# A change to a kernel

A Trainium2 kernel in raw Bass. Each change is traced through the code before it is run; then its result is given, and at the end why.

## The inputs

From the reference program:

~~~python
kernel_name = 'mk_seq_postln_d1_jaxref_r8_07f90b'
~~~

The reference program's inputs, by name, type and shape:

~~~text
L0_attn_x: float32 [16, 256, 128]
L0_attn_Wq: float32 [128, 128]
L0_attn_Wk: float32 [128, 128]
L0_attn_Wv: float32 [128, 128]
L0_attn_Wo: float32 [128, 128]
L0_attn_W_gamma: float32 [2, 64]
L0_attn_b_gamma: float32 [2, 64]
L0_attn_W_lambda: float32 [2, 64]
L0_attn_b_lambda: float32 [2, 64]
L0_ffn_w_gate: float32 [352, 128]
L0_ffn_w_up: float32 [352, 128]
L0_ffn_w_down: float32 [128, 352]
~~~

## The kernel

This version passes the check below. Parts that the changes do not touch are left out, as marked.

~~~python
from contextlib import ExitStack
import concourse.bass as bass
from concourse import mybir
ALU = mybir.AluOpType
ACT = mybir.ActivationFunctionType
AX = mybir.AxisListType
F32 = mybir.dt.float32
I32 = mybir.dt.int32
BF16 = mybir.dt.bfloat16
P = 128
BATCH, T, D = 16, 256, 128
H, DK = 2, 64
FF = 352
BLK = 16
TILES = BATCH * T // P
GT = 4
GW = GT * P
GROUPS = TILES // GT
SEQ = GW // T
PT = 2
PAIRS = TILES // PT
CH = [(0, P), (P, P), (2 * P, FF - 2 * P)]
FB = FF // BLK
DB = D // BLK
HW = PT * FF
NW = HW + PT * D
HB = HW // BLK
NB = NW // BLK
LN_EPS = 1e-5
NORM_MAX = 1e12
LOG_GAIN = 2.0 ** 20
LOG_FLOOR = 2.0 ** -62
EXP_BITS = 0x7F800000
ROUND_GAIN = 1.5 * 2.0 ** 22
SIXTH = (1.0 + 2.0 ** -22) / 6.0
SCALE_MIN = 1e-12
STEP_BASE = 1.125 * 2.0 ** 22
STEP_GAIN = 0.18 ** 0.5 * 2.0 ** 11
ROOT_P = P ** -0.5
MID = P // 2 - 1
MARKS = 2 * GT
CUM_MAX = 76.0
SPAN_MAX = 64.0
PAIR_MAX = 75.0
GATE_MAX = 10.0
def postln_block(nc, xT_d, x_d, wqkv_d, wo_d, gates_d, wg_d, wu_d, wd_d, const_d, out_d):
    ctx = ExitStack()
    with ctx:
        def sb(name, shape, dt=F32):
            return ctx.enter_context(nc.sbuf_tensor(name, shape, dt))
        def sem(name):
            return ctx.enter_context(nc.semaphore(name))
# ... lines 53 to 62 left out
        half = sb("half", [P, GT])
        eps = sb("eps", [P, GT])
# ... lines 65 to 123 left out
        x_norm = sb("x_norm", [P, PT * D])
        x_step = sb("x_step", [P, PT * D], BF16)
        x_sum = sb("x_sum", [P, PT * D])
        h_step = sb("h_step", [P, PT, FF], BF16)
        h_magic = sb("h_magic", [P, PT, FF])
# ... lines 129 to 131 left out
        step_base = sb("step_base", [P, 1])
# ... lines 133 to 135 left out
        hqT = sb("hqT", [P, 2, PT, 3, P])
        res2 = sb("res2", [P, 2, PT, P + 2])
        squares = sb("squares", [P, PT, P])
        sum_sq = sb("sum_sq", [P, 2, PT])
        var_eps2 = sb("var_eps2", [P, PT])
        rstd2 = sb("rstd2", [P, 2, PT])
        shift2 = sb("shift2", [P, 2, PT])
        y_out = sb("y_out", [P, 2, PT, P])
        ps = ctx.enter_context(nc.psum_tensor("ps", [P, 8, 512], F32))
        ps_k, ps_q, ps_v = ps[:, 0, :], ps[:, 1, :], ps[:, 2, :]
# ... lines 146 to 150 left out
        ps_g = ps[:, 0:2, 0:FF]
        ps_up = [ps[:, 2:4, 0:FF], ps[:, 4:6, 0:FF]]
        ps_max = [ps[:, b, FF:FF + NB] for b in (2, 4)]
        ps_inv = [ps[:, b, FF + NB:FF + 2 * NB] for b in (2, 4)]
        ps_ht = ps[:, 6:8, 0:3 * P]
        ps_xt = ps[:, 6, 0:PT * P]
        ps_dn = ps[:, 7, 0:PT * (P + 2)].rearrange("p (t n) -> p t n", t=PT)
        names = """loaded_w loaded_wo loaded_c loaded_x0 loaded_x1 loaded_xr loaded_xtok loaded_ffn pads setup
            k_proj q_proj v_proj k_summed scored u_turned y_summed o_proj
# ... lines 160 to 164 left out
            x_turned x_copied gate_up siluted hidden amaxed scaled padded inverted
            x_normed h_normed x_stepped h_stepped h_based x_summed h_summed x_rounded h_rounded x_quantised h_quantised h_turned h_copied down
            res2_done squared2 eps2_added rstd2_done shift2_done normed2
            stored_a stored_b
            marked spanned reached gate_reached judged counted far_known
            slow_x slow_proj slow_sq slow_ss slow_log slow_rn slow_kn slow_exp slow_plus slow_inv slow_rho
            slow_wr slow_zero slow_sel slow_rows slow_in slow_state slow_prod slow_sum slow_y slow_out
            slow_res slow_stat slow_agg slow_eps slow_pow slow_shift slow_x1""".split()
        S = {n: sem(n) for n in names}
        first_run = {}
        def after(eng, name, count):
            if isinstance(count, int) and count <= 0:
                return
            eng.wait_ge(S[name], count + first_run.get(name, 0))
        def cols(buf, p):
            return buf[:, p, :]
        def blocks(ap):
            return ap.rearrange("p (b k) -> p b k", k=BLK)
        def tiles(ap):
            return ap.rearrange("p (t b) -> p t b", t=PT)
        def tile_blocks(ap):
            return ap.rearrange("p t (b k) -> p t b k", k=BLK)
        def over_tile_blocks(scales):
            n = scales.shape[-1] // PT
            return tiles(scales).unsqueeze(3).to_broadcast([P, PT, n, BLK])
        def over_blocks(scales):
            n = scales.shape[-1]
            return scales.unsqueeze(2).to_broadcast([P, n, BLK])
        def all_steps(eng, step, step2):
            for j in range(4):
                step(j, j % 2, j // 2)
            with eng.Fori(2, GROUPS // 2) as i:
                step(2 * i, 0, i)
                step(2 * i + 1, 1, i)
            step2(0, 0, 0)
            step(GROUPS, 0, GROUPS // 2)
            step(GROUPS + 1, 1, GROUPS // 2)
            step2(1, 1, 0)
            step(GROUPS + 2, 0, GROUPS // 2 + 1)
            ffn_steps(eng, step2, 2)
        def live(j, lag):
            return not isinstance(j, int) or lag <= j < GROUPS + lag
        def ffn_steps(eng, step, first=0):
            for j in range(first, 6):
                step(j, j % 2, j // 2)
            with eng.Fori(3, PAIRS // 2) as i:
                step(2 * i, 0, i)
                step(2 * i + 1, 1, i)
            for j in range(PAIRS, PAIRS + 5):
                step(j, j % 2, j // 2)
        def live2(j, lag):
            return not isinstance(j, int) or lag <= j < PAIRS + lag
        def batch(j):
            return (0 if live2(j, 2) else HW), (NW if live2(j, 0) else HW)
        def second_run(eng, step):
            first_run.update({"x_turned": PAIRS, "x_copied": PAIRS, "gate_up": 2 * PAIRS, "siluted": PAIRS,
                              "hidden": PAIRS, "amaxed": 2 * PAIRS, "scaled": PAIRS + 2, "padded": PAIRS + 2,
                              "inverted": PAIRS + 2, "x_normed": PAIRS, "h_normed": PAIRS, "x_stepped": PAIRS,
                              "h_stepped": PAIRS, "h_based": PAIRS, "x_summed": PAIRS, "h_summed": PAIRS,
                              "x_rounded": PAIRS, "h_rounded": PAIRS,
                              "x_quantised": PAIRS, "h_quantised": PAIRS, "h_turned": 2 * PAIRS,
                              "h_copied": 2 * PAIRS, "down": PAIRS,
                              "res2_done": PAIRS, "squared2": PAIRS,
                              "eps2_added": PAIRS, "rstd2_done": PAIRS, "shift2_done": PAIRS, "normed2": PAIRS,
                              "stored_a": 8 * PAIRS, "stored_b": 8 * PAIRS})
            ffn_steps(eng, step)
            first_run.clear()
        def if_too_far(eng):
            eng.wait_ge(S["far_known"], 1)
            return eng.If(eng.value_load(too_far[0:1, 0:1]) > 0)
        def rounding(j):
            return not isinstance(j, int) or 0 <= j < PAIRS + 2
        w_flat, wq_flat, wt_flat, wc_flat = (w[:, :, :].rearrange("p c k -> p (c k)") for w in (w_raw, w_q, w_t, w_c))
        block = ctx.enter_context(nc.Block())
        @block.sync
        def _(sp):
            sp.dma_start(wqkv[:, :, :], wqkv_d).then_inc(S["loaded_w"], 16)
            sp.dma_start(xT[:, 0, :], xT_d[:, 0:GW]).then_inc(S["loaded_x0"], 16)
            sp.dma_start(consts[:, :, :], const_d).then_inc(S["loaded_c"], 16)
            sp.dma_start(gates[:, :], gates_d).then_inc(S["loaded_w"], 16)
            sp.dma_start(xT[:, 1, :], xT_d[:, GW:2 * GW]).then_inc(S["loaded_x1"], 16)
            sp.dma_start(w_raw[:, 0:2, :], wg_d[0:2 * P, :].rearrange("(c p) k -> p c k", p=P)).then_inc(S["loaded_ffn"], 16)
            sp.dma_start(w_raw[:, 3:5, :], wu_d[0:2 * P, :].rearrange("(c p) k -> p c k", p=P)).then_inc(S["loaded_ffn"], 16)
            sp.wait_ge(S["pads"], 1)
            sp.dma_start(w_raw[0:CH[2][1], 2, :], wg_d[2 * P:FF, :]).then_inc(S["loaded_ffn"], 16)
            sp.dma_start(w_raw[0:CH[2][1], 5, :], wu_d[2 * P:FF, :]).then_inc(S["loaded_ffn"], 16)
            sp.dma_start(w_raw[:, 6:9, :].rearrange("p c k -> p (c k)")[:, 0:FF], wd_d).then_inc(S["loaded_ffn"], 16)
            sp.dma_start(xT[:, 2:GROUPS, :].rearrange("p g t -> p (g t)"), xT_d[:, 2 * GW:]).then_inc(S["loaded_xr"], 16)
            sp.dma_start(wo[:, :], wo_d).then_inc(S["loaded_wo"], 16)
            sp.dma_start(x[:, :, :], x_d.rearrange("(t p) d -> p t d", p=P)).then_inc(S["loaded_xtok"], 16)
            def step(j, p, i):
                if not live2(j, 5):
                    return
                g = j - 5
                after(sp, "normed2", g + 1)
                dst = out_d[bass.ts(g, PT * P), :].rearrange("(t p) d -> p t d", p=P)
                sp.dma_start(dst, y_out[:, p ^ 1]).then_inc(S[("stored_a", "stored_b")[p ^ 1]], 16)
            ffn_steps(sp, step)
            sp.wait_ge(S["stored_a"], 8 * PAIRS)
            sp.wait_ge(S["stored_b"], 8 * PAIRS)
            with if_too_far(sp):
                sp.dma_start(x[:, :, :], x_d.rearrange("(t p) d -> p t d", p=P)).then_inc(S["slow_x"], 16)
                second_run(sp, step)
                sp.wait_ge(S["stored_a"], 16 * PAIRS)
                sp.wait_ge(S["stored_b"], 16 * PAIRS)
        @block.tensor
        def _(pe):
            pe.wait_ge(S["loaded_w"], 32)
            pe.wait_ge(S["loaded_c"], 16)
            def scores(g, p, s):
                after(pe, "v_copied", g + 1)
                after(pe, "q_copied", g + 1)
                for hd in range(H):
                    n, rows = H * s + hd, slice(DK * hd, DK * hd + DK)
                    after(pe, "crossed", 4 * (g - 1) + n + 1)
                    pe.matmul(ps_a[n][:, 0:2 * P], v_sb[rows, p, s * T:s * T + P],
                              q_sb[rows, p, s * T:(s + 1) * T], start=True, stop=True)
                for hd in range(H):
                    n, rows = H * s + hd, slice(DK * hd, DK * hd + DK)
                    pe.matmul(ps_a[n][:, 2 * P:3 * P], v_sb[rows, p, s * T + P:(s + 1) * T],
                              q_sb[rows, p, s * T + P:(s + 1) * T], start=True, stop=True).then_inc(S["scored"], 1)
            def step(j, p, i):
                o = p ^ 1
                if live(j, 0):
                    g = j
                    if isinstance(j, int) and j < 3:
                        pe.wait_ge(S[("loaded_x0", "loaded_x1", "loaded_xr")[j]], 16)
                    rhs = xT[:, bass.ds(g, 1), :].rearrange("p g t -> p (g t)")
# ... lines 293 to 316 left out
                if live(j, 2):
                    g = j - 2
                    if isinstance(j, int) and j == 2:
                        pe.wait_ge(S["loaded_wo"], 16)
                    after(pe, "y_done", g + 1)
# ... lines 322 to 358 left out
            def step2(j, p, i):
# ... lines 360 to 368 left out
                def turn_x(g, q):
                    after(pe, "x_quantised", g + 1)
                    after(pe, "x_copied", g)
                    after(pe, "h_copied", 2 * (g - 4) + 1)
                    for t in range(PT):
                        mm = pe.transpose(ps_xt[:, t * P:(t + 1) * P], b_q[:, q, HW + t * P:HW + (t + 1) * P], ident)
                    mm.then_inc(S["x_turned"], 1)
                def turn_h(t):
                    for c, (at, rows) in enumerate(CH):
                        mm = pe.transpose(ps_ht[0:rows, t, c * P:(c + 1) * P],
                                          b_q[:, p, t * FF + at:t * FF + at + rows], ident)
                    mm.then_inc(S["h_turned"], 1)
                def up(t):
                    return pe.matmul(ps_up[o][:, t, :], xqT[:, o, t, :], wuT[:, :], start=True, stop=True)
# ... lines 383 to 404 left out
                if isinstance(j, int) and j == PAIRS + 2 and not first_run:
                    pe.wait_ge(S["judged"], 1)
                    pe.wait_ge(S["siluted"], PAIRS)
                    pe.matmul(ps_g[0:1, 0, 0:1], far[:, :], ones[:, 0:1], start=True, stop=True).then_inc(S["counted"], 1)
                if live2(j, 0) and not (isinstance(j, int) and j == 0):
                    turn_x(j, p)
                if live2(j, 4):
                    g = j - 4
                    after(pe, "h_copied", 2 * (g + 1))
                    for t in range(PT):
# ... lines 415 to 417 left out
                        mm = pe.matmul(ps_dn[:, t, 0:P], ident,
                                       x1[:, bass.ds(PT * g + t, 1), :].rearrange("p t d -> p (t d)"),
                                       start=False, stop=True, skip_group_check=True)
                    mm.then_inc(S["down"], 1)
            all_steps(pe, step, step2)
            with if_too_far(pe):
# ... lines 424 to 445 left out
        def _(act):
# ... lines 447 to 449 left out
            def cross(g, p, units):
                for n in units:
                    after(act, "masked", 4 * g + n + 1)
                    nc.scalar.copy(a_sb[:, p, n, 1, :], ps_a[n][:, P:2 * P]).then_inc(S["crossed"], 1)
            def step(j, p, i):
                o = p ^ 1
                if live(j, 1):
# ... lines 457 to 459 left out
                    nc.scalar.activation(e_lam[:, :], cols(kn, o), ACT.Exp, scale=gates[:, 0:1],
                                         bias=gates[:, 1:2]).then_inc(S["lam_exp"], 1)
                    after(act, "inv_done", g)
                    nc.scalar.activation(e_gam[:, :], cols(kn, o), ACT.Exp, scale=neg_gates[:, 2:3],
                                         bias=neg_gates[:, 3:4]).then_inc(S["gam_exp"], 1)
                if live(j, 2):
                    g = j - 2
                    after(act, "y_done", g - 1)
                    nc.scalar.activation(cols(fall, p), cent[:, :], ACT.Exp, scale=-1.0,
                                         bias=zero[:, 0:1]).then_inc(S["fall_done"], 1)
                if live(j, 1):
                    g = j - 1
                    after(act, "q_proj", g + 1)
                    after(act, "scored", 4 * (g - 1))
                    nc.scalar.copy(cols(q_sb, o), ps_q).then_inc(S["q_copied"], 1)
                if live(j, 1):
                    g = j - 1
                    after(act, "inv_done", g + 1)
                    after(act, "cum_done", g)
                    nc.scalar.activation(log_inv[:, :], inv_rho[:, :], ACT.Ln, bias=zero[:, 0:1]).then_inc(S["inv_logged"], 1)
                if live(j, 0):
                    after(act, "k_proj", j + 1)
                    after(act, "k_summed", j)
                    nc.scalar.activation(k_sq[:, :], ps_k, ACT.Square).then_inc(S["k_squared"], 1)
                if live(j, 1):
                    g = j - 1
                    after(act, "inv_logged", g + 1)
                    after(act, "written", g)
                    nc.scalar.activation(rho[:, :], log_inv[:, :], ACT.Exp, scale=-1.0,
                                         bias=zero[:, 0:1]).then_inc(S["rho_done"], 1)
                    after(act, "centred", g + 1)
                    after(act, "u_grown", g)
                    nc.scalar.activation(grow[:, :], cent[:, :], ACT.Exp, bias=zero[:, 0:1]).then_inc(S["grow_done"], 1)
                    after(act, "gapped", g + 1)
                    after(act, "u_moved", g)
                    nc.scalar.activation(anchor[:, :], gap[:, :], ACT.Exp, bias=zero[:, 0:1]).then_inc(S["anchored"], 1)
                    after(act, "y_summed", g - 1)
                    cross(g, o, (0, 1))
                if live(j, 0):
                    g = j
                    after(act, "k_summed", g + 1)
                    nc.scalar.activation(ss_log[:, :], ps_ss, ACT.Ln, scale=LOG_GAIN,
                                         bias=log_floor[:, 0:1]).then_inc(S["ss_logged"], 1)
                    after(act, "ss_logged", g + 1)
                    after(act, "k_normed", g)
                    nc.scalar.activation(k_rn[:, :], ss_log[:, :], ACT.Exp, scale=-0.5,
                                         bias=norm_bias[:, 0:1]).then_inc(S["k_rnormed"], 1)
                if live(j, 1):
                    cross(j - 1, o, (2, 3))
                if live(j, 1):
                    g = j - 1
                    after(act, "y_summed", g - 1)
                    for s in range(SEQ):
                        after(act, "u_turned", 2 * g + s + 1)
                        nc.scalar.copy(uT[:, o, s].rearrange("p b t -> p (b t)"), ps_u[s]).then_inc(S["u_copied"], 1)
                if isinstance(j, int) and j == GROUPS:
                    act.wait_ge(S["w_turned"], 1)
                    nc.scalar.copy(wgT[:, :], ps[:, 0, 0:FF]).then_inc(S["w_copied"], 1)
                    nc.scalar.copy(wuT[:, :], ps[:, 1, 0:FF]).then_inc(S["w_copied"], 1)
                    act.wait_ge(S["w_turned"], 2)
                    nc.scalar.copy(wdT[:, 0:2, 0:P], ps[:, 5, 0:2 * P].rearrange("p (c n) -> p c n", c=2))
                    nc.scalar.copy(wdT[0:CH[2][1], 2, 0:P], ps[0:CH[2][1], 5, 2 * P:3 * P]).then_inc(S["w_copied"], 1)
            def step2(j, p, i):
                o = p ^ 1
                def copy_x(g, q):
                    after(act, "x_turned", g + 1)
                    after(act, "gate_up", 2 * (g - 1))
                    nc.scalar.copy(xqT[:, q].rearrange("p t k -> p (t k)"), ps_xt).then_inc(S["x_copied"], 1)
                if isinstance(j, int) and j == 1:
                    copy_x(0, 0)
                if live2(j, 1):
                    g = j - 1
                    after(act, "gate_up", 2 * g + 1)
                    after(act, "hidden", g - 1)
                    nc.scalar.activation(silu[:, o], ps_g, ACT.Silu).then_inc(S["siluted"], 1)
                if live2(j, 4):
                    g = j - 4
                    after(act, "h_turned", 2 * g + 1)
                    after(act, "down", g - 1)
                    nc.scalar.copy(hqT[:, p, 0].rearrange("p c k -> p (c k)"), ps_ht[:, 0, :]).then_inc(S["h_copied"], 1)
                if live2(j, 0):
                    after(act, "x_normed", j + 1)
                    after(act, "x_rounded", j)
                    nc.scalar.activation(x_step[:, :], x_norm[:, :], ACT.Square, scale=STEP_GAIN).then_inc(S["x_stepped"], 1)
                if live2(j, 4):
                    g = j - 4
                    after(act, "h_turned", 2 * g + 2)
                    after(act, "down", g - 1)
                    nc.scalar.copy(hqT[:, p, 1].rearrange("p c k -> p (c k)"), ps_ht[:, 1, :]).then_inc(S["h_copied"], 1)
                if live2(j, 2):
                    g = j - 2
                    after(act, "h_normed", g + 1)
                    after(act, "h_based", g)
                    nc.scalar.activation(h_step[:, :, :], ps_up[p], ACT.Square, scale=STEP_GAIN).then_inc(S["h_stepped"], 1)
                    after(act, "h_stepped", g + 1)
                    after(act, "h_rounded", g)
                    nc.scalar.activation(h_magic[:, :, :], h_step[:, :, :], ACT.Identity,
                                         bias=step_base[:, 0:1]).then_inc(S["h_based"], 1)
                if live2(j, 0) and not (isinstance(j, int) and j == 0):
                    copy_x(j, p)
                if live2(j, 4):
                    g = j - 4
                    after(act, "down", g + 1)
                    after(act, "normed2", g - 1)
                    nc.scalar.copy(res2[:, p], ps_dn).then_inc(S["res2_done"], 1)
                    after(act, "res2_done", g + 1)
                    for t in range(PT):
                        sq = nc.scalar.activation(squares[:, t, :], res2[:, p, t, 0:P], ACT.Square, scale=ROOT_P,
                                                  bias=res2[:, p, t, P + 1:P + 2], accum_out=sum_sq[:, p, t:t + 1])
                    sq.then_inc(S["squared2"], 1)
                if live2(j, 5):
                    g = j - 5
                    after(act, "shift2_done", g + 1)
                    after(act, ("stored_a", "stored_b")[o], 16 * (i - 3 + p))
                    for t in range(PT):
                        last = nc.scalar.activation(y_out[:, o, t, :], res2[:, o, t, 0:P], ACT.Identity,
                                                    scale=rstd2[:, o, t:t + 1], bias=shift2[:, o, t:t + 1])
                    last.then_inc(S["normed2"], 1)
            all_steps(act, step, step2)
            with if_too_far(act):
                nc.scalar.preload_act_table_set("natural_log_exp_and_others")
                with act.Fori(0, GROUPS) as g:
                    act.wait_ge(S["slow_proj"], g + 1)
                    nc.scalar.copy(q_sb[:, 0, :], ps[:, 1, :])
                    nc.scalar.copy(v_sb[:, 0, :], ps[:, 2, :])
                    nc.scalar.activation(k_sq[:, :], ps[:, 0, :], ACT.Square).then_inc(S["slow_sq"], 1)
                    act.wait_ge(S["slow_ss"], g + 1)
                    nc.scalar.activation(ss_log[:, :], ps[:, 3, :], ACT.Ln, scale=LOG_GAIN,
                                         bias=log_floor[:, 0:1]).then_inc(S["slow_log"], 1)
                    act.wait_ge(S["slow_log"], g + 1)
                    nc.scalar.activation(k_rn[:, :], ss_log[:, :], ACT.Exp, scale=-0.5,
                                         bias=norm_bias[:, 0:1]).then_inc(S["slow_rn"], 1)
                    act.wait_ge(S["slow_kn"], g + 1)
                    nc.scalar.activation(e_lam[:, :], kn[:, 0, :], ACT.Exp, scale=gates[:, 0:1], bias=gates[:, 1:2])
                    nc.scalar.activation(e_gam[:, :], kn[:, 0, :], ACT.Exp, scale=neg_gates[:, 2:3],
                                         bias=neg_gates[:, 3:4]).then_inc(S["slow_exp"], 1)
                act.wait_ge(S["slow_x1"], GROUPS + 1)
                second_run(act, step2)
        @block.vector
        def _(dve):
            v = nc.vector
            v.memset(w_raw[64:P, 2, :], 0.0)
            v.memset(w_raw[64:P, 5, :], 0.0)
            v.memset(w_raw[:, 8, FF - 2 * P:P], 0.0).then_inc(S["pads"], 1)
            v.memset(ones[:, :], 1.0)
            v.memset(cum_max[:, :], CUM_MAX)
            v.memset(log_floor[:, :], LOG_FLOOR)
            v.memset(norm_bias[:, :], 10.0 * 0.6931471805599453)
            v.memset(zero[:, :], 0.0)
            v.memset(step_base[:, :], STEP_BASE)
            v.memset(half[:, :], -0.5)
            v.memset(eps[:, :], LN_EPS)
            v.memset(reach_gain[:, 0:1], 1.0)
            v.memset(reach_gain[:, 1:3], SPAN_MAX / PAIR_MAX)
# ... lines 614 to 618 left out
            def weight_scales():
                dve.wait_ge(S["loaded_ffn"], 80)
                v.tensor_reduce(w_pad[:, :], blocks(w_flat), AX.X, ALU.max, apply_absolute_value=True).then_inc(S["w_amax"], 1)
                dve.wait_ge(S["w_amax"], 1)
                v.tensor_scalar(w_scale[:, :], w_pad[:, :], 1.0 / 6.0, SCALE_MIN, ALU.mult, ALU.max).then_inc(S["w_sc"], 1)
                v.tensor_scalar(w_pad[:, :], w_pad[:, :], SIXTH, SCALE_MIN, ALU.mult, ALU.max).then_inc(S["w_pd"], 1)
                dve.wait_ge(S["w_pd"], 1)
                v.reciprocal(w_inv[:, :], w_pad[:, :]).then_inc(S["w_iv"], 1)
            def weight_magic():
                dve.wait_ge(S["w_nrm"], 1)
                v.tensor_scalar(wt_flat.bitcast(I32), w_flat.bitcast(I32), EXP_BITS, None, ALU.bitwise_and).then_inc(S["w_ex"], 1)
                dve.wait_ge(S["w_ex"], 1)
                v.tensor_scalar(wc_flat, wt_flat, ROUND_GAIN, ROUND_GAIN, ALU.mult, ALU.max).then_inc(S["w_cc"], 1)
            def judge_reach():
# ... lines 633 to 641 left out
                s4 = spans[:, :].rearrange("p (s h) -> p s h", h=4)
                v.tensor_tensor(m4[:, :, 0], s4[:, :, 1], s4[:, :, 2], ALU.add).then_inc(S["spanned"], 1)
                dve.wait_ge(S["spanned"], 2)
                v.tensor_reduce(reach[:, 2:3], m4[:, :, 0], AX.X, ALU.max).then_inc(S["reached"], 1)
# ... lines 646 to 657 left out
            def mask(g, p, units):
                for n in units:
                    after(dve, "scored", 4 * g + n + 1)
                    pair = ps_a[n].rearrange("p (b t) -> p b t", b=3)[:, 0:3:2, :]
                    v.tensor_tensor(a_sb[:, p, n, 0:3:2, :], pair, causal.unsqueeze(1).to_broadcast([P, 2, P]),
                                    ALU.mult).then_inc(S["masked"], 1)
            def step(j, p, i):
                o = p ^ 1
                if live(j, 1):
                    g = j - 1
                    after(dve, "lam_exp", g + 1)
                    v.tensor_scalar(one_plus[:, :], e_lam[:, :], 1.0, None, ALU.add).then_inc(S["plus_one"], 1)
                    after(dve, "plus_one", g + 1)
                    after(dve, "gam_exp", g + 1)
                    after(dve, "inv_logged", g)
                    v.scalar_tensor_tensor(out=inv_rho[:, :], in0=e_gam[:, :], scalar=1.0, in1=one_plus[:, :],
                                           op0=ALU.add, op1=ALU.mult).then_inc(S["inv_done"], 1)
                    after(dve, "v_proj", g + 1)
                    after(dve, "scored", 4 * (g - 1))
# ... lines 677 to 684 left out
                if live(j, 1):
                    g = j - 1
                    after(dve, "inv_logged", g + 1)
                    for t in range(GT):
                        tile = slice(t * P, (t + 1) * P)
                        last = v.tensor_tensor_scan(cum[:, tile], log_inv[:, tile], cum_max[:, :], 0.0,
                                                    ALU.add, ALU.min)
                    last.then_inc(S["cum_done"], 1)
                    after(dve, "cum_done", g + 1)
                    c3 = cum[:, :].rearrange("p (t k) -> p t k", k=P)
# ... lines 695 to 705 left out
                    v.scalar_tensor_tensor(out=wr[:, :], in0=rho[:, :], scalar=-1.0, in1=cols(kn, o),
                                           op0=ALU.add, op1=ALU.mult).then_inc(S["written"], 1)
                if live(j, 1):
                    after(dve, "y_summed", j - 2)
                    mask(j - 1, o, (0, 1))
                if live(j, 2):
# ... lines 712 to 715 left out
                    v.tensor_tensor(res[:, p].rearrange("p t d -> p (t d)"),
                                    x[:, bass.ts(g, GT), :].rearrange("p t d -> p (t d)"), ps_o,
                                    ALU.add).then_inc(S["res_done"], 1)
                if live(j, 1):
                    mask(j - 1, o, (2, 3))
# ... lines 721 to 751 left out
                if isinstance(j, int) and j == GROUPS + 1:
                    dve.wait_ge(S["w_turned"], 2)
                    v.tensor_reduce(wd_sum[:, 0:2], ps[:, 5, 0:2 * P].rearrange("p (c n) -> p c n", c=2), AX.X, ALU.add)
                    v.tensor_reduce(wd_sum[0:CH[2][1], 2:3], ps[0:CH[2][1], 5, 2 * P:3 * P], AX.X,
                                    ALU.add).then_inc(S["wd_summed"], 1)
                    dve.wait_ge(S["wd_summed"], 1)
                    for at, gain in ((P, -1.0 / P), (P + 1, -ROOT_P / P)):
# ... lines 759 to 762 left out
            def step2(j, p, i):
# ... lines 764 to 768 left out
                if live2(j, 2):
                    g = j - 2
                    after(dve, "siluted", g + 1)
                    after(dve, "gate_up", 2 * (g + 1))
                    v.tensor_tensor(ps_up[p], silu[:, p], ps_up[p], ALU.mult).then_inc(S["hidden"], 1)
                if isinstance(j, int) and j == 0:
                    b_max, b_inv = block_max, block_inv
# ... lines 776 to 781 left out
                if live2(j, 3):
                    g = j - 3
                    after(dve, "h_based", g + 1)
                    after(dve, "h_rounded", g)
                    v.tensor_tensor(h_sum[:, :, :], h_magic[:, :, :], ps_up[o], ALU.add).then_inc(S["h_summed"], 1)
                if live2(j, 2):
                    after(dve, "hidden", j - 1)
# ... lines 789 to 795 left out
                if rounding(j):
# ... lines 797 to 816 left out
                    if live2(j, 0):
                        v.tensor_tensor(blocks(x_norm[:, :]), blocks(src),
                                        over_blocks(b_inv[:, HB:NB]), ALU.mult).then_inc(S["x_normed"], 1)
                    if live2(j, 2):
                        v.tensor_tensor(tile_blocks(ps_up[p]), tile_blocks(ps_up[p]),
                                        over_tile_blocks(block_inv[:, 0:HB]), ALU.mult).then_inc(S["h_normed"], 1)
                if live2(j, 0):
                    after(dve, "x_stepped", j + 1)
                    v.scalar_tensor_tensor(out=x_sum[:, :], in0=x_step[:, :], scalar=STEP_BASE,
                                           in1=x_norm[:, :], op0=ALU.add, op1=ALU.add).then_inc(S["x_summed"], 1)
                    after(dve, "x_summed", j + 1)
                    v.scalar_tensor_tensor(out=x_round[:, p], in0=x_step[:, :], scalar=STEP_BASE,
                                           in1=x_sum[:, :], op0=ALU.add, op1=ALU.subtract).then_inc(S["x_rounded"], 1)
            all_steps(dve, step, step2)
            with if_too_far(dve):
                v.memset(one_plus[:, :], 0.0).then_inc(S["slow_prod"], 1)
                with dve.Fori(0, GROUPS) as g:
# ... lines 834 to 836 left out
                    dve.wait_ge(S["slow_exp"], g + 1)
                    v.tensor_scalar(one_plus[:, :], e_lam[:, :], 1.0, None, ALU.add).then_inc(S["slow_plus"], 1)
                    dve.wait_ge(S["slow_plus"], g + 1)
                    v.scalar_tensor_tensor(out=inv_rho[:, :], in0=e_gam[:, :], scalar=1.0, in1=one_plus[:, :],
                                           op0=ALU.add, op1=ALU.mult).then_inc(S["slow_inv"], 1)
                    dve.wait_ge(S["slow_inv"], g + 1)
                    v.reciprocal(rho[:, :], inv_rho[:, :]).then_inc(S["slow_rho"], 1)
                    dve.wait_ge(S["slow_rho"], g + 1)
                    v.scalar_tensor_tensor(out=wr[:, :], in0=rho[:, :], scalar=-1.0, in1=kn[:, 0, :],
                                           op0=ALU.add, op1=ALU.mult).then_inc(S["slow_wr"], 1)
                    dve.wait_ge(S["slow_wr"], g + 1)
                    v.memset(y_sum[:, :], 0.0).then_inc(S["slow_sum"], 1)
                    with dve.Fori(0, DK) as n:
# ... lines 850 to 859 left out
                        dve.wait_ge(S["slow_sum"], g * (DK + 1) + n + 1)
                        v.tensor_tensor(y_sum[:, :], y_sum[:, :], cent[:, :], ALU.add).then_inc(S["slow_sum"], 1)
                    dve.wait_ge(S["slow_sum"], (g + 1) * (DK + 1))
                    v.tensor_scalar(yT[:, 0, :], y_sum[:, :], -1.0, None, ALU.mult).then_inc(S["slow_y"], 1)
                    dve.wait_ge(S["slow_out"], g + 1)
                    v.tensor_tensor(res[:, 0].rearrange("p t d -> p (t d)"),
                                    x[:, bass.ts(g, GT), :].rearrange("p t d -> p (t d)"), ps[:, 6, :],
                                    ALU.add).then_inc(S["slow_res"], 1)
                    dve.wait_ge(S["slow_res"], g + 1)
                    for t in range(GT):
# ... lines 870 to 880 left out
        def _(pool):
            gp = nc.gpsimd
            pool.wait_ge(S["setup"], 1)
            def step(j, p, i):
                o = p ^ 1
                if live(j, 1):
                    g = j - 1
                    after(pool, "grow_done", g + 1)
                    after(pool, "written", g + 1)
                    after(pool, "u_turned", 2 * (g - 1))
                    for s in range(SEQ):
                        seq = slice(s * T, (s + 1) * T)
                        last = gp.tensor_tensor(u_sb[:, o, s, 0:3:2, :], wr[:, seq].rearrange("p (b t) -> p b t", b=2),
                                                grow[:, seq].rearrange("p (b t) -> p b t", b=2), ALU.mult)
                    last.then_inc(S["u_grown"], 1)
                    after(pool, "u_grown", g + 1)
                    after(pool, "anchored", g + 1)
                    gp.tensor_tensor(u_sb[:, o, :, 1, :], u_sb[:, o, :, 0, :],
                                     anchor[:, :].unsqueeze(2).to_broadcast([P, SEQ, P]), ALU.mult).then_inc(S["u_moved"], 1)
                if live(j, 2):
                    g = j - 2
                    after(pool, "agg_done", g + 1)
                    gp.tensor_tensor(var_eps[:, p, :], mv[:, p, :, 1], eps[:, :], ALU.add).then_inc(S["eps_added"], 1)
                    after(pool, "eps_added", g + 1)
                    gp.tensor_tensor(rstd[:, p, :], var_eps[:, p, :], half[:, :], ALU.pow).then_inc(S["rstd_done"], 1)
                if isinstance(j, int) and j == 0:
                    pool.wait_ge(S["w_iv"], 1)
                    gp.tensor_tensor(blocks(w_flat), blocks(w_flat), over_blocks(w_inv[:, :]), ALU.mult).then_inc(S["w_nrm"], 1)
                if isinstance(j, int) and j == 1:
                    pool.wait_ge(S["w_cc"], 1)
                    gp.tensor_tensor(wt_flat, wc_flat, w_flat, ALU.add).then_inc(S["w_sum"], 1)
                if isinstance(j, int) and j == 2:
                    pool.wait_ge(S["w_sum"], 1)
                    gp.tensor_tensor(w_flat, wt_flat, wc_flat, ALU.subtract).then_inc(S["w_rnd"], 1)
                if isinstance(j, int) and j == 3:
                    pool.wait_ge(S["w_rnd"], 1)
                    pool.wait_ge(S["w_sc"], 1)
                    gp.tensor_tensor(blocks(wq_flat), blocks(w_flat), over_blocks(w_scale[:, :]), ALU.mult).then_inc(S["w_qd"], 1)
            def step2(j, p, i):
                o = p ^ 1
                if live2(j, 3):
                    g = j - 3
                    after(pool, "h_summed", g + 1)
                    after(pool, "h_quantised", g)
                    gp.tensor_tensor(h_round[:, :], h_magic[:, :, :].rearrange("p t f -> p (t f)"),
                                     h_sum[:, :, :].rearrange("p t f -> p (t f)"), ALU.subtract).then_inc(S["h_rounded"], 1)
                    after(pool, "h_rounded", g + 1)
                    after(pool, "h_turned", 2 * (g - 1))
                    gp.tensor_tensor(blocks(b_q[:, o, 0:HW]), blocks(h_round[:, :]),
                                     over_blocks(block_scale[:, o, 0:HB]), ALU.mult).then_inc(S["h_quantised"], 1)
                if live2(j, 0):
                    after(pool, "x_rounded", j + 1)
                    after(pool, "x_turned", j - 1)
                    gp.tensor_tensor(blocks(b_q[:, p, HW:NW]), blocks(x_round[:, p]),
                                     over_blocks(block_scale[:, p, HB:NB]), ALU.mult).then_inc(S["x_quantised"], 1)
                if live2(j, 5):
                    g = j - 5
                    after(pool, "squared2", g + 1)
                    after(pool, "normed2", g - 1)
                    gp.tensor_tensor(var_eps2[:, :], sum_sq[:, o, :], eps[:, 0:PT], ALU.add).then_inc(S["eps2_added"], 1)
                    after(pool, "eps2_added", g + 1)
                    gp.tensor_tensor(rstd2[:, o, :], var_eps2[:, :], half[:, 0:PT], ALU.pow).then_inc(S["rstd2_done"], 1)
                    after(pool, "rstd2_done", g + 1)
                    gp.tensor_tensor(shift2[:, o, :], res2[:, o, :, P], rstd2[:, o, :],
                                     ALU.mult).then_inc(S["shift2_done"], 1)
            all_steps(pool, step, step2)
            with if_too_far(pool):
                gp.tensor_tensor(fold[:, :], ident[:, 0:DK], ident[:, DK:P], ALU.add).then_inc(S["slow_zero"], 1)
                pool.wait_ge(S["slow_zero"], 1)
                gp.memset(var_eps[:, 0, :], 0.0).then_inc(S["slow_x1"], 1)
                with pool.Fori(0, GROUPS) as g:
                    with pool.Fori(0, DK) as n:
                        pool.wait_ge(S["slow_prod"], g * DK + n + 1)
                        at = pool.snap(n)
                        gp.tensor_tensor(row_sel[:, :], head_ones, fold[:, bass.ds(at, 1)].to_broadcast([P, P]),
                                         ALU.mult).then_inc(S["slow_sel"], 1)
                    pool.wait_ge(S["slow_agg"], g + 1)
                    gp.tensor_tensor(var_eps[:, 0, :], mv[:, 0, :, 1], eps[:, :], ALU.add).then_inc(S["slow_eps"], 1)
                    gp.tensor_tensor(shifted[:, 0], res[:, 0], mv[:, 0, :, 0:1].to_broadcast([P, GT, P]),
                                     ALU.subtract).then_inc(S["slow_shift"], 1)
                    pool.wait_ge(S["slow_eps"], g + 1)
                    gp.tensor_tensor(rstd[:, 0, :], var_eps[:, 0, :], half[:, :], ALU.pow).then_inc(S["slow_pow"], 1)
                    pool.wait_ge(S["slow_pow"], g + 1)
                    pool.wait_ge(S["slow_shift"], g + 1)
                    at = pool.snap(GT * g)
                    gp.tensor_tensor(x1[:, bass.ds(at, GT), :], shifted[:, 0],
                                     rstd[:, 0, :].unsqueeze(2).to_broadcast([P, GT, P]), ALU.mult).then_inc(S["slow_x1"], 1)
                pool.wait_ge(S["slow_x1"], GROUPS + 1)
                second_run(pool, step2)
def kernel(**inputs):
    import numpy as np
    import concourse.bacc as bacc
    from concourse.bass_utils import run_bass_kernel_spmd
    def arr(name):
        return np.asarray(inputs[name])
# ... lines 976 to 996 left out
    args = [nc.dram_tensor(n, a.shape, mybir.dt.from_np(a.dtype), kind="ExternalInput").ap() for n, a in arrays.items()]
    args.append(nc.dram_tensor("out", (BATCH * T, D), F32, kind="ExternalOutput").ap())
# ... lines 999 to 1002 left out
~~~

## The check

Each version is built for the chip and then run in the instruction-level simulator with its race detector on. The run must end, and the outputs must be finite and agree with the reference within bounds. A version can fail by a data race, a semaphore race, a deadlock, NaN or inf, wrong values, a read of memory that it has not written, or a refusal by the build. The simulator fills memory that was never written with NaN and refuses most reads of bytes that still belong to an earlier tile.

## Change 1, to the kernel above

~~~diff
--- before.py
+++ after.py
@@ -205,12 +205,12 @@
         def live(j, lag):
             return not isinstance(j, int) or lag <= j < GROUPS + lag
         def ffn_steps(eng, step, first=0):
-            for j in range(first, 6):
+            for j in range(first, 8):
                 step(j, j % 2, j // 2)
-            with eng.Fori(3, PAIRS // 2) as i:
+            with eng.Fori(4, PAIRS // 2) as i:
                 step(2 * i, 0, i)
                 step(2 * i + 1, 1, i)
-            for j in range(PAIRS, PAIRS + 5):
+            for j in range(PAIRS, PAIRS + 6):
                 step(j, j % 2, j // 2)
         def live2(j, lag):
             return not isinstance(j, int) or lag <= j < PAIRS + lag
@@ -253,12 +253,12 @@
             sp.dma_start(wo[:, :], wo_d).then_inc(S["loaded_wo"], 16)
             sp.dma_start(x[:, :, :], x_d.rearrange("(t p) d -> p t d", p=P)).then_inc(S["loaded_xtok"], 16)
             def step(j, p, i):
-                if not live2(j, 5):
+                if not live2(j, 6):
                     return
-                g = j - 5
+                g = j - 6
                 after(sp, "normed2", g + 1)
                 dst = out_d[bass.ts(g, PT * P), :].rearrange("(t p) d -> p t d", p=P)
-                sp.dma_start(dst, y_out[:, p ^ 1]).then_inc(S[("stored_a", "stored_b")[p ^ 1]], 16)
+                sp.dma_start(dst, y_out[:, p]).then_inc(S[("stored_a", "stored_b")[p]], 16)
             ffn_steps(sp, step)
             sp.wait_ge(S["stored_a"], 8 * PAIRS)
             sp.wait_ge(S["stored_b"], 8 * PAIRS)
@@ -527,25 +527,20 @@
                     nc.scalar.copy(xqT[:, q].rearrange("p t k -> p (t k)"), ps_xt).then_inc(S["x_copied"], 1)
                 if isinstance(j, int) and j == 1:
                     copy_x(0, 0)
+                if live2(j, 5):
+                    g = j - 5
+                    after(act, "down", g + 1)
+                    after(act, "normed2", g - 1)
+                    nc.scalar.copy(res2[:, o], ps_dn).then_inc(S["res2_done"], 1)
+                if live2(j, 0):
+                    after(act, "x_normed", j + 1)
+                    after(act, "x_rounded", j)
+                    nc.scalar.activation(x_step[:, :], x_norm[:, :], ACT.Square, scale=STEP_GAIN).then_inc(S["x_stepped"], 1)
                 if live2(j, 1):
                     g = j - 1
                     after(act, "gate_up", 2 * g + 1)
                     after(act, "hidden", g - 1)
                     nc.scalar.activation(silu[:, o], ps_g, ACT.Silu).then_inc(S["siluted"], 1)
-                if live2(j, 4):
-                    g = j - 4
-                    after(act, "h_turned", 2 * g + 1)
-                    after(act, "down", g - 1)
-                    nc.scalar.copy(hqT[:, p, 0].rearrange("p c k -> p (c k)"), ps_ht[:, 0, :]).then_inc(S["h_copied"], 1)
-                if live2(j, 0):
-                    after(act, "x_normed", j + 1)
-                    after(act, "x_rounded", j)
-                    nc.scalar.activation(x_step[:, :], x_norm[:, :], ACT.Square, scale=STEP_GAIN).then_inc(S["x_stepped"], 1)
-                if live2(j, 4):
-                    g = j - 4
-                    after(act, "h_turned", 2 * g + 2)
-                    after(act, "down", g - 1)
-                    nc.scalar.copy(hqT[:, p, 1].rearrange("p c k -> p (c k)"), ps_ht[:, 1, :]).then_inc(S["h_copied"], 1)
                 if live2(j, 2):
                     g = j - 2
                     after(act, "h_normed", g + 1)
@@ -555,25 +550,32 @@
                     after(act, "h_rounded", g)
                     nc.scalar.activation(h_magic[:, :, :], h_step[:, :, :], ACT.Identity,
                                          bias=step_base[:, 0:1]).then_inc(S["h_based"], 1)
+                if live2(j, 4):
+                    g = j - 4
+                    after(act, "h_turned", 2 * g + 1)
+                    after(act, "down", g - 1)
+                    nc.scalar.copy(hqT[:, p, 0].rearrange("p c k -> p (c k)"), ps_ht[:, 0, :]).then_inc(S["h_copied"], 1)
+                if live2(j, 4):
+                    g = j - 4
+                    after(act, "h_turned", 2 * g + 2)
+                    after(act, "down", g - 1)
+                    nc.scalar.copy(hqT[:, p, 1].rearrange("p c k -> p (c k)"), ps_ht[:, 1, :]).then_inc(S["h_copied"], 1)
                 if live2(j, 0) and not (isinstance(j, int) and j == 0):
                     copy_x(j, p)
-                if live2(j, 4):
-                    g = j - 4
-                    after(act, "down", g + 1)
-                    after(act, "normed2", g - 1)
-                    nc.scalar.copy(res2[:, p], ps_dn).then_inc(S["res2_done"], 1)
+                if live2(j, 5):
+                    g = j - 5
                     after(act, "res2_done", g + 1)
                     for t in range(PT):
-                        sq = nc.scalar.activation(squares[:, t, :], res2[:, p, t, 0:P], ACT.Square, scale=ROOT_P,
-                                                  bias=res2[:, p, t, P + 1:P + 2], accum_out=sum_sq[:, p, t:t + 1])
+                        sq = nc.scalar.activation(squares[:, t, :], res2[:, o, t, 0:P], ACT.Square, scale=ROOT_P,
+                                                  bias=res2[:, o, t, P + 1:P + 2], accum_out=sum_sq[:, o, t:t + 1])
                     sq.then_inc(S["squared2"], 1)
-                if live2(j, 5):
-                    g = j - 5
+                if live2(j, 6):
+                    g = j - 6
                     after(act, "shift2_done", g + 1)
-                    after(act, ("stored_a", "stored_b")[o], 16 * (i - 3 + p))
+                    after(act, ("stored_a", "stored_b")[p], 16 * (i - 3))
                     for t in range(PT):
-                        last = nc.scalar.activation(y_out[:, o, t, :], res2[:, o, t, 0:P], ACT.Identity,
-                                                    scale=rstd2[:, o, t:t + 1], bias=shift2[:, o, t:t + 1])
+                        last = nc.scalar.activation(y_out[:, p, t, :], res2[:, p, t, 0:P], ACT.Identity,
+                                                    scale=rstd2[:, p, t:t + 1], bias=shift2[:, p, t:t + 1])
                     last.then_inc(S["normed2"], 1)
             all_steps(act, step, step2)
             with if_too_far(act):
@@ -933,15 +935,15 @@
                     after(pool, "x_turned", j - 1)
                     gp.tensor_tensor(blocks(b_q[:, p, HW:NW]), blocks(x_round[:, p]),
                                      over_blocks(block_scale[:, p, HB:NB]), ALU.mult).then_inc(S["x_quantised"], 1)
-                if live2(j, 5):
-                    g = j - 5
+                if live2(j, 6):
+                    g = j - 6
                     after(pool, "squared2", g + 1)
                     after(pool, "normed2", g - 1)
-                    gp.tensor_tensor(var_eps2[:, :], sum_sq[:, o, :], eps[:, 0:PT], ALU.add).then_inc(S["eps2_added"], 1)
+                    gp.tensor_tensor(var_eps2[:, :], sum_sq[:, p, :], eps[:, 0:PT], ALU.add).then_inc(S["eps2_added"], 1)
                     after(pool, "eps2_added", g + 1)
-                    gp.tensor_tensor(rstd2[:, o, :], var_eps2[:, :], half[:, 0:PT], ALU.pow).then_inc(S["rstd2_done"], 1)
+                    gp.tensor_tensor(rstd2[:, p, :], var_eps2[:, :], half[:, 0:PT], ALU.pow).then_inc(S["rstd2_done"], 1)
                     after(pool, "rstd2_done", g + 1)
-                    gp.tensor_tensor(shift2[:, o, :], res2[:, o, :, P], rstd2[:, o, :],
+                    gp.tensor_tensor(shift2[:, p, :], res2[:, p, :, P], rstd2[:, p, :],
                                      ALU.mult).then_inc(S["shift2_done"], 1)
             all_steps(pool, step, step2)
             with if_too_far(pool):
~~~

### Trace

1. The hunks, in order.
   - `ffn_steps`: prologue to j=7, `Fori(4, PAIRS // 2)`, epilogue to j=PAIRS+5.
   - SP `step`: store lag 5→6, `y_out[:, p]`, semaphore `[p]`.
   - ACT `step2`, first hunk: the `res2` copy (from `ps_dn`, bank 7) moves to lag 5 and to the front, slot `o`. `x_step` goes before `silu`, and the two `hqT` copies leave their old places.
   - ACT `step2`, second hunk: the `hqT` copies (banks 6, 7) now follow `h_magic`. Squares run at lag 5 with slot `o`. `y_out` runs at lag 6 with slot `p` and wait `16 * (i - 3)`.
   - Pool `step2`: the eps, pow and shift block moves to lag 6, slot `p`.

2. Trip counts. PAIRS=16. Calls are j=0..7, loop i=4..7 giving j=8..15, then 16..21: each j once. `all_steps` issues step2(0) and step2(1), then `ffn_steps(..., 2)`. `live2(j, 6)` holds as an int for 6, 7 and 16..21, and symbolically for 8..15: 16 groups. `live2(j, 5)` holds for 5..20: 16 groups. Would a loop trip touch a negative group? The smallest symbolic j is 8, so g=2 at lag 6. Closed. Engines without a lag-6 block call step2(21) and printed conditions skip it; j=6 and 7 merely become ints.

3. Slot parity. At lag 5, g=j-5 has parity `o`; at lag 6, g=j-6 has parity `p`. j=6: ACT writes `y_out[:, 0]` from `res2[:, 0]`, group 0, which the copy at j=5 (p=1, o=0) filled. j=9: group 4 enters slot 0, and j=10 normalises group 4 from slot 0. j=21: group 15, slot 1, written at j=20 with o=1. `sum_sq`, `rstd2` and `shift2` use the same parity on Pool and ACT. Closed.

4. Store semaphores. g=2(i-3)+p, so i-3 stores of that parity precede it. j=6,7: count 0, skipped. j=8: i=4, `stored_a` ≥ 16, group 0 landed before group 2 overwrites slot 0. j=21: i=10, 112 on `stored_b`, seven stores. SP waits `normed2` ≥ g+1 before store g, and that increment follows the previous same-parity store's full count. Could two stores in flight fill one count? No: the Trainium skill's page on DMA warns of that sharing, and here the next DMA of a parity is issued only after the earlier ones reached their full 16 each. The finish is 8×16=128=`8 * PAIRS` on each.

5. `res2` lifetime. The copy for g=j-5 waits `normed2` ≥ g-1=j-6, which is groups 0..j-7. Group j-7 is the previous occupant; its `y_out` write is at ACT step j-1, earlier in ACT's queue. No self-deadlock. Pool's read of that slot raised `shift2_done` before that `y_out`, so it is ordered too. First trips: j=5, g=0 and j=6, g=1 skip (counts -1, 0); j=7 waits 1, met at j=6. Last: j=20 waits 14, from j=19.

6. Statistics. Squares g=j-5 wait `res2_done` ≥ g+1, the producing copy, so the same-engine read is fenced. They write `sum_sq[:, o]`, whose previous reader was Pool for g-2; `normed2` ≥ g-1 already passed in step 5 covers it. Pool at step j waits `squared2` ≥ j-5, made at ACT step j-1. `rstd2[:, p]` and `shift2[:, p]` were last read by `y_out` of g-2, covered by `normed2` ≥ g-1. `var_eps2` is single: the next add follows the wait on `rstd2_done` in the same queue. `squares` is never read, and its rewrite comes after the `res2_done` ≥ g+1 wait, on a copy that ACT issued after the previous squares.

7. Bank 7. `ps_dn` is columns 0:260 and `ps_ht[:, 1]` is 0:384 of bank 7. With the copy of group j-5 now at step j, can PE's `turn_h(1)` of group j-4 at step j run over it? The call and its waits are in left-out lines 383 to 404. What can be tested is ordering: the copy was formerly among the last ACT work of step j-1, so events of ACT step j-1 before it could not fence it. A guard on `res2_done` ≥ j-4 stays exact, because the copy's increment sequence is unchanged. The unseen line is not guessed at; PE lines are unaltered.

8. Cycle through that guard. Suppose PE holds `turn_h(1)` for `res2_done` ≥ j-4. ACT raises it at the front of step j, after `down` ≥ j-4 (PE step j-1) and `normed2` ≥ j-6 (ACT step j-1). ACT's `h_turned` ≥ 2g+2 wait comes later. No cycle. Had the copy stayed late at lag 5, it would have closed one; the new front position avoids it.

9. `x_step` before `silu`. It waits `x_normed` ≥ j+1 from DVE step j. Does DVE step j before that need ACT step j? `hidden` g=j-2 needs `siluted` ≥ j-1 (ACT step j-1) and `gate_up` ≥ 2(j-1) (groups to j-2). `h_sum` g=j-3 needs `h_based` ≥ j-2 (ACT step j-1) and `h_rounded` ≥ j-3 (Pool step j-1). No printed wait reaches `siluted` ≥ j. At j=1 `copy_x(0, 0)` stays ahead, so `gate_up` ≥ 1 can come. Lines 797 to 816 are left out.

10. `hqT` copies after `h_magic`. `turn_x(j)` waits `h_copied` ≥ 2(j-4)+1, met by the first copy of g=j-4. Before it ACT needs `gate_up` ≥ 2(j-1)+1 and `h_normed` ≥ j-1. Printed PE order places `turn_x` and the down projection after the left-out block, and the DVE work of step j up to `h_normed` has no printed wait on `turn_x(j)`. `copy_x(j)` still follows both copies, so it can wait `x_turned` ≥ j+1. `hqT[:, p]` waits `down` ≥ g-1, its previous reader g-2. Closed. Example j=8: `x_step` 8, silu 7, h 6, copies of group 4 on `h_turned` 9 and 10, `turn_x(8)` on `h_copied` 9.

11. Reads of PSUM by ACT. `ps_g` for group j-1 waits its gate. `ps_up[p]` for j-2 waits `h_normed`; the later DVE read waits `h_based`. `ps_ht[:, 1]` is read before `down` of g writes bank 7, since PE waits `h_copied` ≥ 2(g+1). The next `ps_dn` read is at step j+1, after `down` ≥ g+1. By the printed waits each of these reads follows its writer; PE's waits before its gate, `up` and `turn_h(1)` writes stand in left-out lines 383 to 404.

12. Tail and second run. The PE count at j=18 waits `siluted` ≥ 16, raised at ACT j=16; nothing ACT needs there is later than PE j=18. `second_run` offsets are per-run totals: still 16 for each affected counter, 32 for `h_copied`, 128 for each store counter. The skipped zero counts of the second run begin after the `slow_x1` chain, which depends on work after SP's first-run store waits.

13. Weighing. No fault is found. The riskiest new access is the late read of `ps_dn` in bank 7 beside `turn_h(1)`; the copy's place at the front of the step, `after(act, "down", g + 1)` followed by `res2_done`, permits the guard without a cycle, though PE's own wait is not printed. For slots, `after(act, "normed2", g - 1)` closes reuse. The forecast is a pass, with the remaining doubt in left-out PE and DVE waits.

Verdict before the run: it passes the check (chance of passing: 87 in 100).

### Result

The version passed the check. It also gave the right result on a Trainium2 chip.

## Why change 1 passed

A near version deadlocked:

~~~text
DeadlockException: Deadlock detected!
simulate(): machine quiescent with 41 timeline(s) still parked — deadlock:
  core 0 I-1544: parked on SemWait { wait: SyncWait { sync_type: semaphore, id: 187, ant_name: Some("down"), wait_mode: sem_ge_imm, wait_value: Some(1), wait_reg: None }, receive_overhead_ns: 8 }
  core 0 I-2712: parked on SemWait { wait: SyncWait { sync_type: semaphore, id: 168, ant_name: Some("siluted"), wait_mode: sem_ge_imm, wait_value: Some(4), wait_reg: None }, receive_overhead_ns: 11 }
[cut]
~~~

From that version to this one (the hunks that bear on the fault; 4 others are left out):

~~~diff
--- before.py
+++ after.py
@@ -530,18 +530,16 @@
                 if live2(j, 5):
                     g = j - 5
-                    after(act, "res2_done", g + 1)
-                    for t in range(PT):
-                        sq = nc.scalar.activation(squares[:, t, :], res2[:, o, t, 0:P], ACT.Square, scale=ROOT_P,
-                                                  bias=res2[:, o, t, P + 1:P + 2], accum_out=sum_sq[:, o, t:t + 1])
-                    sq.then_inc(S["squared2"], 1)
+                    after(act, "down", g + 1)
+                    after(act, "normed2", g - 1)
+                    nc.scalar.copy(res2[:, o], ps_dn).then_inc(S["res2_done"], 1)
                 if live2(j, 0):
                     after(act, "x_normed", j + 1)
                     after(act, "x_rounded", j)
                     nc.scalar.activation(x_step[:, :], x_norm[:, :], ACT.Square, scale=STEP_GAIN).then_inc(S["x_stepped"], 1)
-                if live2(j, 4):
-                    g = j - 4
-                    after(act, "down", g + 1)
-                    after(act, "normed2", g - 1)
-                    nc.scalar.copy(res2[:, p], ps_dn).then_inc(S["res2_done"], 1)
+                if live2(j, 1):
+                    g = j - 1
+                    after(act, "gate_up", 2 * g + 1)
+                    after(act, "hidden", g - 1)
+                    nc.scalar.activation(silu[:, o], ps_g, ACT.Silu).then_inc(S["siluted"], 1)
                 if live2(j, 2):
                     g = j - 2
@@ -553,9 +551,4 @@
                     nc.scalar.activation(h_magic[:, :, :], h_step[:, :, :], ACT.Identity,
                                          bias=step_base[:, 0:1]).then_inc(S["h_based"], 1)
-                if live2(j, 1):
-                    g = j - 1
-                    after(act, "gate_up", 2 * g + 1)
-                    after(act, "hidden", g - 1)
-                    nc.scalar.activation(silu[:, o], ps_g, ACT.Silu).then_inc(S["siluted"], 1)
                 if live2(j, 4):
                     g = j - 4
~~~

The easiest break is ACT waiting for a `down` that needs ACT's own later copies. PE raises `down` for group g after `after(pe, "h_copied", 2 * (g + 1))`, and only ACT's two `hqT` copies raise `h_copied`.

The new `res2` copy stands at the front of ACT's step, but under `if live2(j, 5)` with `g = j - 5`. The `hqT` copies of that group ran at ACT step j-1, so `after(act, "down", g + 1)` asks for work already fed. At j=5 it waits `down` ≥ 1, and `h_copied` reached 2 at j=4.

The near version kept the copy at `live2(j, 4)` while placing it ahead of the `hqT` copies of the same group. At j=4 ACT waits `down` ≥ 1, PE needs `h_copied` ≥ 2, and both copies sit behind the wait. I-1544, parked on `down` with value 1, is likely that wait. Silu of group 3 was also behind it, so `siluted` stopped at 3. I-2712, wanting 4, is likely DVE's `after(dve, "siluted", g + 1)` with g=3.

The rule comes from the code's waits plus the Trainium skill's statement that ScalarE's queue is strict FIFO. The message shows the two awaited values, 1 and 4; it does not print the counts that were reached, which follow from the code.

The trace in hindsight. The forecast was right. Step 8 decided it: it set `down` ≥ j-4 at PE step j-1, ahead of ACT's front copy. Step 11 quoted the `h_copied` ≥ 2(g+1) wait but did not join it to that copy, so the near version's cycle was never written out.



Steps 7 and 8 assumed a `res2_done` guard in left-out PE lines; steps 9 and 10 lean on left-out PE and DVE lines; step 12's claim about the `slow_x1` chain rests on left-out lines too. The pass settles that the first run neither hangs nor races in the simulator, and the chip run gave the right result. Whether the second run was entered is not shown.

To carry over. When a copy moves ahead of other work on the same in-order engine, follow its wait through the other engine's waits and check that every increment needed comes from an earlier instruction of that queue, or that the lag was raised to make it so.
